# A change to a kernel

A Trainium2 kernel in raw Bass for eight cores. Each change is traced through the code before it is run; then its result is given, and at the end why.

## The inputs

From the reference program:

~~~python
kernel_name = 'mk_seq_preln_d1_jaxref_2048_32a997'
def setup_inputs(seed: int = 0):
    np.random.seed(seed)
    _w = jnp.asarray
    def _L0_attn_setup():
        import jax, jax.numpy as jnp
        import numpy as np
        D_MODEL = 2048
        D_INNER = 4096
        LN_EPS = 1e-05
        key = jax.random.key(seed)
        k1, k2, k3, k4 = jax.random.split(key, 4)
        B, S = (2, 4096)
        x = jax.random.normal(k1, (B, S, D_MODEL), dtype=jnp.float32)
        gamma = jnp.ones((D_MODEL,), dtype=jnp.float32)
        beta = jnp.zeros((D_MODEL,), dtype=jnp.float32)
        W_in = jax.random.normal(k2, (2 * D_INNER, D_MODEL), dtype=jnp.float32) * 0.02
        W_out = jax.random.normal(k3, (D_MODEL, D_INNER), dtype=jnp.float32) * 0.02
        dt_min, dt_max = (0.001, 0.1)
        dt = jax.random.uniform(k4, (D_INNER,), dtype=jnp.float32) * (dt_max - dt_min) + dt_min
        return {'x': x, 'gamma': gamma, 'beta': beta, 'W_in': W_in, 'W_out': W_out, 'dt': dt}
    _L0_attn_in = _L0_attn_setup()
    def _L0_ffn_setup():
        import jax, jax.numpy as jnp
        import numpy as np
        DIM = 2048
        HID = 5632
        ZERO_POINT = 128.0
        def _qlinear(x, wq, scale):
            W = (wq.astype(jnp.float32) - ZERO_POINT) * scale[:, None]
            return jnp.einsum('bsd,hd->bsh', x, W)
        key = jax.random.key(seed)
        ks = jax.random.split(key, 7)
        B, S = (4, 2048)
        sg = jax.random.uniform(ks[1], (HID,)) * (0.02 / np.sqrt(DIM)) + 0.0001
        su = jax.random.uniform(ks[3], (HID,)) * (0.02 / np.sqrt(DIM)) + 0.0001
        sd = jax.random.uniform(ks[5], (DIM,)) * (0.02 / np.sqrt(HID)) + 0.0001
        return {'x': jax.random.normal(ks[0], (B, S, DIM), dtype=jnp.float32), 'wq_gate': jax.random.randint(ks[2], (HID, DIM), 0, 256, dtype=jnp.int32), 's_gate': sg, 'wq_up': jax.random.randint(ks[4], (HID, DIM), 0, 256, dtype=jnp.int32), 's_up': su, 'wq_down': jax.random.randint(ks[6], (DIM, HID), 0, 256, dtype=jnp.int32), 's_down': sd}
    _L0_ffn_in = _L0_ffn_setup()
    _d = {
        "L0_attn_x": _L0_attn_in["x"],
        "L0_attn_gamma": _L0_attn_in["gamma"],
        "L0_attn_beta": _L0_attn_in["beta"],
        "L0_attn_W_in": _L0_attn_in["W_in"],
        "L0_attn_W_out": _L0_attn_in["W_out"],
        "L0_attn_dt": _L0_attn_in["dt"],
        "L0_ffn_wq_gate": _L0_ffn_in["wq_gate"],
        "L0_ffn_s_gate": _L0_ffn_in["s_gate"],
        "L0_ffn_wq_up": _L0_ffn_in["wq_up"],
        "L0_ffn_s_up": _L0_ffn_in["s_up"],
        "L0_ffn_wq_down": _L0_ffn_in["wq_down"],
        "L0_ffn_s_down": _L0_ffn_in["s_down"],
    }
    _x0 = _d["L0_attn_x"]
    _d["L0_attn_x"] = jax.random.normal(jax.random.fold_in(jax.random.key(seed), 1), (4, 8192, 2048), dtype=_x0.dtype)
    del _x0
    return _d
~~~

## The kernel

This version passes the check below. Parts that the changes do not touch are left out, as marked.

~~~python
import math
import numpy as np
import concourse.bass as bass
import concourse.mybir as mybir
from concourse.bass_utils import run_bass_kernel_spmd
from concourse.alu_op_type import AluOpType as OP
F32 = mybir.dt.float32
BF16 = mybir.dt.bfloat16
I32 = mybir.dt.int32
AF = mybir.ActivationFunctionType
AX = mybir.AxisListType.X
NCORES = 8
TPC = 4096
T = 1024
HT = 512
NS = TPC // T
D = 2048
ND = 16
NZ = 32
H = 5632
NH = 44
EPS = 1e-5
NWB = 7
NXS = 5
# ... lines 25 to 28 left out
MMT = 0.2155
MAGIC = 0x5F3759DF
class Plan:
# ... lines 32 to 34 left out
    def op(self, eng, key, fn, waits=(), lab=None, sem=None):
        self.n += 1
        self.q[eng].append((key, self.n, fn, tuple(waits), lab, sem))
    def settle(self):
        self.at, cnt = {}, {}
        for eng, ops in self.q.items():
            ops.sort(key=lambda o: (o[0], o[1]))
            for key, n, fn, waits, lab, sem in ops:
                if sem is None and (eng != "pe" or lab is not None):
                    sem_, step = eng, 1
                elif sem is not None:
                    sem_, step = sem, 16
# ... lines 47 to 49 left out
                if lab is not None:
                    assert lab not in self.at, lab
                    self.at[lab] = (sem_, cnt[sem_], key, n)
        self.total = cnt
        for eng, ops in self.q.items():
            for key, n, fn, waits, lab, sem in ops:
                for w in waits:
                    assert self.at[w][2:] < (key, n), (eng, lab, w, key, self.at[w])
    def emit(self, eng, E, sems):
        seen, own = {}, 0
        for key, n, fn, waits, lab, sem in self.q[eng]:
# ... lines 61 to 65 left out
            compute = sem is None and eng in ("dve", "act", "pool")
# ... lines 67 to 70 left out
            if sem is not None:
                ins.then_inc(sems[sem], 16)
            elif eng != "pe" or lab is not None:
                ins.then_inc(sems[eng], 1)
                own += 1
def build_program():
    nc = bass.Bass("TRN2", target_bir_lowering=False, dynamic_dma_scratch_size=4096)
    x_in = nc.dram_tensor("x", [NS, ND, 128, T], F32, kind="ExternalInput")
    xr_in = nc.dram_tensor("xr", [NS, 8, 128, D], F32, kind="ExternalInput")
    idm_in = nc.dram_tensor("idm", [128, 128], F32, kind="ExternalInput")
    out_hbm = nc.dram_tensor("out", [NS, ND, 128, T], F32, kind="ExternalOutput")
    winT = nc.dram_tensor("winT", [2 * NZ, 128, D], F32, kind="ExternalInput")
    woutT = nc.dram_tensor("woutT", [2 * ND, 128, D], F32, kind="ExternalInput")
    wqg = nc.dram_tensor("wqg", [NH, 128, D], I32, kind="ExternalInput")
    wqu = nc.dram_tensor("wqu", [NH, 128, D], I32, kind="ExternalInput")
    wqd = nc.dram_tensor("wqd", [4 * ND, 128, 11 * 128], I32, kind="ExternalInput")
    sg_in = nc.dram_tensor("sgc", [128, NH], F32, kind="ExternalInput")
    su_in = nc.dram_tensor("suc", [128, NH], F32, kind="ExternalInput")
    sd_in = nc.dram_tensor("sdc", [128, ND], F32, kind="ExternalInput")
    gc_in = nc.dram_tensor("gcc", [128, ND], F32, kind="ExternalInput")
    bc_in = nc.dram_tensor("bcc", [128, ND], F32, kind="ExternalInput")
    dtc_in = nc.dram_tensor("dtc", [128, NZ], F32, kind="ExternalInput")
    win_s = nc.dram_tensor("win_s", [2 * NZ, 128, D], BF16, kind="Internal")
# ... lines 94 to 99 stand in the diff
    xc_s = nc.dram_tensor("xc_s", [NS, 8, 128, 7 * HT], BF16, kind="Internal")
    P = Plan()
    import contextlib
    with contextlib.ExitStack() as st:
        def sb(name, shape, dt):
            return st.enter_context(nc.sbuf_tensor(name, shape, dt))
        ar = sb("ar", [128, 68480], BF16)
        wb = [sb(f"wb{i}", [128, D], BF16) for i in range(NWB)]
        xs = [sb(f"xs{i}", [128, T], F32) for i in range(NXS)]
        tbb = sb("tbb", [128, 2 * T], F32)
        tb = [tbb[:, 0:T], tbb[:, T:2 * T]]
        gs = [sb(f"gs{i}", [128, T], F32) for i in range(4)]
        mu = sb("mu", [128, T], F32)
        r1 = sb("r1", [128, T], F32)
        ac = sb("ac", [128, T], F32)
        mr = gs[3]
        ones = sb("ones", [128, 128], F32)
# ... lines 117 to 119 left out
        sdt = sb("sdt", [128, ND], F32)
        gct = sb("gct", [128, ND], F32)
        bct = sb("bct", [128, ND], F32)
        dtw = sb("dtw", [128, NZ], F32)
        sm = sb("sm", [128, 4], F32)
        idf = sb("idf", [128, 128], F32)
        cols = sb("cols", [128, 76], F32)
        pp = [st.enter_context(nc.psum_tensor(f"pp{i}", [128, T], F32)) for i in range(4)]
        xnT = ar[:, 0:ND * T]
        QB, AB, OB = ND * T, 28672, 61440
        def actv(h, lo=0, hi=T):
            return ar[:, AB + h * T + lo:AB + h * T + hi]
        qi_f = [ar[:, QB + i * 4096:QB + (i + 1) * 4096].bitcast(F32) for i in range(NQI)]
        qb = [ar[:, QB + i * 2816:QB + (i + 1) * 2816].bitcast(I32) for i in range(3)]
        qa = [ar[:, QB + 8448 + i * 1408:QB + 8448 + (i + 1) * 1408] for i in range(2)]
        qo = [ar[:, OB + i * 1408:OB + (i + 1) * 1408] for i in range(5)]
        cm = [cols[:, 0:8], cols[:, 8:16]]
        cr = [cols[:, 16:24], cols[:, 24:32]]
        cv, cy, ct = cols[:, 32:40], cols[:, 40:48], cols[:, 48:56]
        vp = [cols[:, 56:64], cols[:, 64:72]]
        cp = cols[:, 72:76]
        xnat = [ar[:, AB + t * 4096:AB + (t + 1) * 4096].bitcast(F32) for t in range(8)]
        xnn = [x[:, :].bitcast(BF16) for x in (xs[0], xs[1], xs[2], xs[3], tb[0], tb[1], ac, r1)]
        idb = gs[3][:, 512:576].bitcast(BF16)
        dmb = [gs[3][:, 0:128], gs[3][:, 128:256]]
        bnb = gs[3][:, 256:280]
        mv = gs[3][:, 288:304]
        def xc(i, k):
            o = (k * 7 + i - 1) * HT
            return ar[:, o:o + HT]
        def xq(i):
            return tbb[:, (i - 1) * HT // 2:i * HT // 2].bitcast(BF16)
        def ax(i, j):
            o = AB + ((i - 1) * NJ + j) * HT
# ... lines 154 to 160 stand in the diff
                     + [f"xl{i}" for i in range(NXS)] + [f"xw{i}" for i in range(NXS)])
        sems = {n: st.enter_context(nc.semaphore("s_" + n)) for n in sem_names}
        P.op("pool", -1001, lambda E: E.dma_start(dtw[:, :], dtc_in[:, :]), lab="cdw", sem="cdw")
        consts = [(idf, idm_in), (gct, gc_in), (bct, bc_in), (sgt, sg_in), (sut, su_in), (sdt, sd_in)]
        for i, (t_, h_) in enumerate(consts):
            P.op("pool", -1000 + i, lambda E, t_=t_, h_=h_: E.dma_start(t_[:, :], h_[:, :]),
                 lab="cst" if i == len(consts) - 1 else None, sem="cst")
        P.op("dve", -1000, lambda E: E.memset(ones[:, :], 1.0 / D), lab="ones")
        P.op("dve", -999, lambda E: E.memset(m128[:, :], -128.0), lab="m128")
        P.op("act", -99, lambda E: E.activation(idb, idf[:, :], AF.Copy), ["cst"], "idb")
        dps = pp[0]
        P.op("dve", -98, lambda E: E.tensor_reduce(sm[:, 0:1], dtw[:, :], AX, OP.min), ["cdw"], "dtm0")
        P.op("pe", -97, lambda E: E.matmul(dps[0:1, 0:128], sm[:, 0:1], idf[:, :], start=True, stop=True), ["dtm0", "cst"], "dtrow")
        P.op("dve", -54.4, lambda E: E.tensor_reduce(sm[0:1, 2:3], dps[0:1, 0:128], AX, OP.min), ["dtrow"], "dtm1")
        P.op("pe", -54.3, lambda E: E.matmul(dps[:, 256:257], ones[0:1, :], sm[0:1, 2:3], start=True, stop=True), ["dtm1", "ones"], "dtall")
        P.op("dve", -53.4, lambda E: E.tensor_single_scalar(sm[:, 1:2], dps[:, 256:257], float(D), OP.mult), ["dtall"], "dtmin")
        P.op("act", -53.3, lambda E: E.activation(dtw[:, :], dtw[:, :], AF.Exp, scale=-1.0, bias=sm[:, 1:2]), ["dtmin"], "dtex")
        P.op("dve", -52.4, lambda E: E.tensor_reduce(sm[:, 2:3], dtw[:, :], AX, OP.add), ["dtex"], "dts0")
        P.op("pe", -52.3, lambda E: E.matmul(dps[:, 260:261], ones[:, :], sm[:, 2:3], start=True, stop=True), ["dts0"], "dtsum")
        P.op("dve", -20.5, lambda E: E.reciprocal(sm[:, 3:4], dps[:, 260:261]), ["dtsum"], "dtrec")
        P.op("dve", -20.4, lambda E: E.tensor_scalar(dtw[:, :], dtw[:, :], sm[:, 3:4], 1.0 / D, OP.mult, OP.mult), (), "dtw")
        clock = {"t": 0.0, "u": 0}
        free = {}
        def unit(dur):
            u = clock["u"]
            clock["u"] += 1
            t = clock["t"]
            clock["t"] = t + dur
            return u, t, t + dur
        slabs = []
        def slab_use(src, n, kept, t0, t1, last):
            slabs.append((src, n, kept, t0, t1, last))
            return len(slabs) - 1
        def mm_unit(parts, moving, mwait):
            nk = sum(p[3] for p in parts)
            u, t0, t1 = unit(2 * nk * MMT)
            ps = pp[u % 4]
            t = t0
            done = 0
            for kind, idx, k0, n in parts:
                te = t + 2 * n * MMT
                g = slab_use({"win": win_s, "wout": wout_s}[kind][idx], D, [f"st:{kind}:{idx}"], t, te, f"su{len(slabs)}")
                for j in range(n):
                    for hf in range(2):
                        k = k0 + j
                        waits = [f"sl{g}"] if j == 0 and hf == 0 else []
                        if done == 0 and hf == 0 and u >= 4:
                            waits.append(free[u - 4])
                        if hf == 0 and mwait(k) is not None:
                            waits.append(mwait(k))
                        last = j == n - 1 and hf == 1
                        P.op("pe", t + (2 * j + hf) * MMT,
                             lambda E, ps=ps, hf=hf, g=g, j=j, k=k, a=done == 0, z=done == nk - 1: E.matmul(
                                 ps[:, hf * HT:(hf + 1) * HT], wb[g % NWB][:, j * 128:(j + 1) * 128],
                                 moving(k, hf), start=a, stop=z),
                             waits, f"su{g}" if last else None)
                    done += 1
                t = te
            return u, ps, f"su{g}", t1
        phase = {"two": False}
        sets = {"v": 0}
        set_free = {}
        def take_set():
            v = sets["v"]
            sets["v"] = v + 1
            if v >= 3:
                return v, pp[v % 3], set_free[v - 3]
            return v, pp[v % 3], [free[max(u for u in free if u % 4 == v % 3)]]
        def release(u, lab):
            if phase["two"]:
# ... lines 231 to 250 stand in the diff
        def place_streams():
            jobs.sort(key=lambda j: j[:2])
            freed = []
            for i, (t, _, src, waits, use) in enumerate(jobs):
                s = i % NXS
                tl = t - 25.0
                w = list(waits)
                if i >= NXS:
                    labs, tf = freed[i - NXS]
                    w += labs if isinstance(labs, list) else [labs]
# ... lines 261 to 282 stand in the diff
                    P.op("dve", t, lambda E: E.tensor_tensor(xs[s][:, :], xs[s][:, :], mu[:, :], OP.subtract),
                         [ld, f"{tag}mu"], f"{tag}c{c}")
                    P.op("act", t + .5, lambda E: E.activation(xs[s][:, :], xs[s][:, :], AF.Square), [f"{tag}c{c}"], f"{tag}q{c}")
                    if c == 0:
                        P.op("dve", t + 3, lambda E: E.tensor_copy(ac[:, :], xs[s][:, :]), [f"{tag}q{c}"], f"{tag}v{c}")
                    else:
                        P.op("dve", t + 3, lambda E: E.tensor_tensor(ac[:, :], ac[:, :], xs[s][:, :], OP.add),
                             [f"{tag}q{c}"], f"{tag}v{c}")
                    return f"{tag}v{c}", t + 3
# ... lines 292 to 317 stand in the diff
                hold = {}
                def one(i, sl, ld, t_, k=k, hold=hold, h=0):
                    hold[h] = sl
                    c = 2 * (k % 2) + h
                    P.op("act", t_ + h * .1, lambda E: E.activation(xs[sl][:, :], xs[sl][:, :], AF.Identity, accum_out=cp[:, c:c + 1]),
                         [ld], f"ss{s}:{k}:{h}")
                    if h == 1:
                        P.op("dve", t_ + 3.0, lambda E: E.tensor_scalar(nm[:, k:k + 1], cp[:, c - 1:c], cp[:, c:c + 1], -1.0 / D,
                                                                      OP.add, OP.mult), [f"ss{s}:{k}:1"], f"nm{s}:{k}")
                        for g in range(2):
                            z = hold[g]
                            P.op("act", t_ + 6.0 + g * .1, lambda E, z=z, g=g: E.activation(
                                xs[z][:, :], xs[z][:, :], AF.Square, bias=nm[:, k:k + 1], accum_out=vp[g][:, k:k + 1]),
                                [f"nm{s}:{k}"], f"sv{s}:{k}:{g}")
                    return f"sv{s}:{k}:{h}", t_ + 6.2
                stream(t + k * dt - .001, xr_in[s, k, :, 0:T], ["T0"], one)
                stream(t + k * dt, xr_in[s, k, :, T:D], ["T0"], lambda i, sl, ld, t_, one=one: one(i, sl, ld, t_, h=1))
            t += 7 * dt + 9.0
# ... lines 336 to 359 stand in the diff
                    return f"xn{s}:{c}", t + 1
                return f
            for c in range(ND):
                stream(t + c * dt, x_in[s, c], [], use(c))
        xp = [gs[0], gs[1]]
        xp_free = [[], []]
        def ln2_apply(s, t0, dt, zdone):
            for k in range(8):
                t = t0 + k * dt
                for i in range(2):
                    sl = i
                    c = k + 8 * i
                    P.op("sp", t - .55 * dt + i * .1, lambda E, sl=sl, c=c: E.dma_start(xp[sl][:, :], x2_s[s, c]),
                         [f"x2w{s}:{c}"] + xp_free[sl], f"xp{s}:{c}", f"xp{sl}")
# ... lines 374 to 380 stand in the diff
                P.op("act", t + 2.1, lambda E, x=x22, k=k: E.activation(xc(5, k), x, AF.Copy), [f"xh{s}:{k + 8}"], f"xa{s}:{k}")
                for n, (i, p, q, op_) in enumerate([(1, x11, x22, OP.add), (3, x12, x22, OP.subtract), (4, x21, x11, OP.subtract),
                                                    (6, x11, x12, OP.add), (7, x21, x22, OP.add)]):
                    P.op("dve", t + .5 + n * .01, lambda E, i=i, p=p, q=q, op_=op_, k=k: E.tensor_tensor(xc(i, k), p, q, op_),
                         zdone, f"xv{s}:{k}" if n == 4 else None)
                for i in range(2):
                    xp_free[i] = [f"xv{s}:{k}", f"xa{s}:{k}"]
        def ln2_keep(s, t0, dt):
            for k in range(8):
                t = t0 + k * dt
                hold = {}
                def first(i, sl, ld, t_, k=k, hold=hold):
                    hold["a"] = (sl, ld)
                    return [f"xv{s}:{k}", f"xa{s}:{k}"], t_ + .5 * dt
                def second(i, sl, ld, t_, k=k, hold=hold):
                    tiles = [hold["a"], (sl, ld)]
# ... lines 397 to 403 stand in the diff
                    P.op("act", t_ + .2 * dt, lambda E: E.activation(xq(2), x11, AF.Copy), [f"xh{s}:{k}"] + kept)
                    P.op("act", t_ + .23 * dt, lambda E: E.activation(xq(5), x22, AF.Copy), [f"xh{s}:{k + 8}"], f"xa{s}:{k}")
                    for n, (i, p, q, op_) in enumerate([(1, x11, x22, OP.add), (3, x12, x22, OP.subtract), (4, x21, x11, OP.subtract),
                                                        (6, x11, x12, OP.add), (7, x21, x22, OP.add)]):
                        P.op("dve", t_ + (.2 + n * .05) * dt, lambda E, i=i, p=p, q=q, op_=op_: E.tensor_tensor(xq(i), p, q, op_),
                             kept, f"xv{s}:{k}" if n == 4 else None)
                    P.op("pool", t_ + .5 * dt, lambda E: E.dma_start(xc_s[s, k], tbb[:, 0:7 * HT // 2].bitcast(BF16)),
                         [f"xv{s}:{k}", f"xa{s}:{k}"], f"xcw{s}:{k}", f"xv{k % 2}")
                    return [f"xv{s}:{k}", f"xa{s}:{k}"], t_ + .5 * dt
                stream(t - .001, x2_s[s, k], [f"x2w{s}:{k}"], first)
                stream(t, x2_s[s, k + 8], [f"x2w{s}:{k + 8}"], second)
        def ln2_load(s, t, dt, w):
            for k in range(8):
                P.op("sp", t + k * dt, lambda E, k=k: E.dma_start(ar[:, k * 7 * HT:(k + 1) * 7 * HT], xc_s[s, k]),
                     w + [f"xcw{s}:{k}"], f"xk{s}:{k}", f"xk{k}")
        q_freed = []
        def staging(t, src):
# ... lines 421 to 428 left out
            P.op("sp", tl, lambda E: E.dma_start(qi_f[s], src), ws, f"q{i}", f"qi{s}")
            return qi_f[s], f"q{i}"
        MS = [(0, 5), (0, 2), (1, 5), (1, 2), (0, 1), (1, 1), (0, 3), (0, 4), (1, 3), (1, 4), (0, 6), (0, 7), (1, 6), (1, 7)]
        groups = [("gu", p, g) for p in range(NP2) for g in range(2)] + [("dn", q * NDP + d, 0) for q in range(2) for d in range(NDP)]
        def stored(kind, a, g, i):
            return f"st:{kind}:{a}:{g}:{i}"
        def dst_of(kind, a, g, i):
            if kind == "gu":
# ... lines 437 to 442 left out
        def convert(j, t, dt):
            kind, a, g = groups[j]
# ... lines 445 to 455 left out
            before = {0: ["c6"], 1: ["c7"], 2: ["c6"], 3: ["c2"]}
            for m, b in enumerate([0, 3, 1, 2]):
                N = 4 * j + m
                tc = t + m * .25 * dt
                lab = f"{name[b]}:{j}"
# ... lines 461 to 532 left out
        def first_half(h, by_dve, t_col, t_norm, t_tr):
            lo = 4 * h
# ... lines 535 to 549 left out
            for c in range(ND):
                ps = pp[c % 4][:, HT:T]
                w = [f"xn0:{h}:{c - 4}"] if c >= 4 else ([f"xn0:0:{12 + c}"] if h else [])
                for i in range(4):
                    P.op("pe", t_tr + c * .45 + i * .1, lambda E, ps=ps, i=i, c=c: E.matmul(
                        ps[:, i * 128:(i + 1) * 128], xnn[lo + i][:, c * 128:(c + 1) * 128], idb, start=True, stop=True),
                        w + ["idb"] + [f"nz{t}" for t in range(lo, lo + 4)] if i == 0 else [], f"tr{h}:{c}" if i == 3 else None)
                dst = xnT[:, c * T + h * HT:c * T + (h + 1) * HT]
                if c % 2:
                    P.op("dve", t_tr + c * .45 + .4, lambda E, ps=ps, dst=dst, c=c: E.tensor_scalar(
                        dst, ps, gct[:, c:c + 1], bct[:, c:c + 1], OP.mult, OP.add), [f"tr{h}:{c}", "cst"], f"xn0:{h}:{c}")
                else:
                    P.op("act", t_tr + c * .45 + .4, lambda E, ps=ps, dst=dst, c=c: E.activation(
                        dst, ps, AF.Identity, scale=gct[:, c:c + 1], bias=bct[:, c:c + 1]), [f"tr{h}:{c}", "cst"], f"xn0:{h}:{c}")
# ... lines 564 to 571 left out
        P.op("pe", -11.9, lambda E: E.matmul(pp[0][:, HT:HT + 128], idb, idb, start=True, stop=True), ["xn0:0:12"], "T0")
        first = []
        for i in range(4):
            u, _, _ = unit(0)
            d = 16 * MMT
            g = slab_use(win_s[i], D, [f"st:win:{i}"], i * d, 21.5 + (i + 1) * d, f"su{len(slabs)}")
            for hf in range(2):
                for k in range(ND):
                    t = (21.5 if hf else 0.0) + i * d + k * MMT
                    w = [f"xn0:{hf}:{k}"] if i == 0 else []
                    if (i, hf, k) == (0, 0, 0):
                        w.append("dtrec")
                    if k == 0:
                        w += [f"xn0:1:{12 + i}"] if hf else [f"sl{g}"]
                    last = k == ND - 1
                    P.op("pe", t, lambda E, u=u, g=g, hf=hf, k=k: E.matmul(
                        pp[u][:, hf * HT:(hf + 1) * HT], wb[g % NWB][:, k * 128:(k + 1) * 128], xnT[:, k * T + hf * HT:k * T + (hf + 1) * HT],
                        start=k == 0, stop=k == ND - 1), w, (f"su{g}" if hf else f"h0:{i}") if last else None)
# ... lines 590 to 623 stand in the diff
                z_last[s] = gu[2]
            to0 = clock["t"]
            if nxt:
                ln1_apply(s + 1, to0 + 9.0, 12.0, [z_last[s]])
            for d in range(ND):
                u, ps, lab, t1 = mm_unit([("wout", 2 * d, 0, 16), ("wout", 2 * d + 1, 16, 16)], a_moving,
# ... lines 630 to 637 stand in the diff
                            P.op("dve", t + 6.4, lambda E: E.tensor_copy(tb[1], xs[sl][:, :]), [f"asw{s - 1}"] if s else [f"tr1:{ND - 1}"], f"as{s}:{d}")
                        else:
                            P.op("dve", t + 6.4, lambda E: E.tensor_tensor(tb[1], tb[1], xs[sl][:, :], OP.add), (), f"as{s}:{d}")
                        P.op("pool", t + 5.7, lambda E: E.dma_start(x2_s[s, d], xs[sl][:, :]), [f"x2{s}:{d}"],
                             f"x2w{s}:{d}", f"xw{sl}")
                        if d == ND - 1:
                            P.op("pool", t + 7.0, lambda E: E.dma_start(acc_s[s], tb[1]), [f"as{s}:{d}"], f"asw{s}", "aw")
                        return [f"x2w{s}:{d}", f"as{s}:{d}"], t + 13.0
                    return f
                stream(t1 - 5.0, x_in[s, d], [], use())
                free[u] = f"x2{s}:{d}"
            s_out_last[s] = lab
            if s:
                conv_at += [(tz0 + 12.0 * (s == 1), to0, 18 if s == NS - 1 else 17)]
                if nxt:
                    conv_at += [(to0, clock["t"], 4)]
            if s == NS - 1:
# ... lines 655 to 663 left out
        phase["two"] = True
        last_gate = f"ac{NS - 1}:{NZ - 1}:1"
        RT = [gs[0][:, 0:HT], gs[0][:, HT:T], gs[1][:, 0:HT], gs[1][:, HT:T]]
        r_free = [[last_gate] for _ in range(4)]
        r_rot = [0]
        z_free = [[free[max(u for u in free if u % 4 == 3)]] for _ in range(2)]
        u11, g12, g21, g11 = gs[2][:, 0:HT], gs[2][:, HT:T], gs[3][:, 0:HT], gs[3][:, HT:T]
        def duo(tag, nk, late, moving, mwait, slab_of):
            sets_ = [take_set() for _ in range(2)]
# ... lines 673 to 685 left out
            for n in range(14):
                key, src, ncol, kept, off, opens, closes = slab_of(n, *MS[n])
# ... lines 688 to 696 left out
            for n, k0, k1 in runs:
# ... lines 698 to 701 left out
                sl, off = first[n, "g"]
                for k in range(k0, k1):
                    w = list(mwait(i, k))
# ... lines 705 to 770 left out
        def dn_duo(s, q, w):
# ... lines 772 to 775 left out
            def mwait(i, k):
                return [(f"ca{s}:" if i in (2, 5) else f"cv{s}:") + str(q * NJ + k)]
            X, Y, R, te = duo(tag, NJ, w == 0, ax, mwait, slab_of)
            dst = y_s if q == 0 else out_hbm
            for g in range(2):
                d = 2 * w + g
                r, ri = R[g]
                lo, hi = slice(0, HT), slice(HT, T)
                def rows(dd, first, early, late, g=g, r=r, d=d):
                    src = x2_s[s, dd] if q == 0 else y_s[s, dd]
                    kept = f"x2w{s}:{dd}" if q == 0 else f"yw{s}:{dd}"
                    sd = sdt[:, dd:dd + 1]
                    def use(i, sl, ld, t):
                        def add(at, half, ps, ws, lab):
                            v = xs[sl][:, half]
                            P.op("dve", at, lambda E: E.scalar_tensor_tensor(v, ps, sd, v, OP.mult, OP.add), ws, lab)
                        add(te[g, 1] + .4 + .1 * (dd >= 8), first, r, [ld, f"rr{tag}:{g}", "cst"], f"pr{tag}:{dd}")
                        (eh, eb, el, em), (lh, lb, ll, lm) = early, late
                        add(te[g, em] + .1, eh, eb, [f"m{tag}:{g}:{em}"], el)
                        add(te[g, lm] + .1, lh, lb, [f"m{tag}:{g}:{lm}"], ll)
                        done = f"{'yw' if q == 0 else 'ow'}{s}:{dd}"
                        P.op("pool", te[g, lm] + .6, lambda E: E.dma_start(dst[s, dd], xs[sl][:, :]), [ll], done, f"xw{sl}")
                        return done, te[g, lm] + 8.0
                    stream(te[g, 1] + .3 + .01 * (dd >= 8), src, [kept], use)
                rows(d, lo, (hi, X[g], f"e12{tag}:{g}", 3), (lo, Y[g], f"e11{tag}:{g}", 7))
                rows(d + 8, hi, (lo, Y[g], f"e21{tag}:{g}", 4), (hi, X[g], f"e22{tag}:{g}", 6))
                r_free[ri] = [f"pr{tag}:{d + 8}"]
            return f"m{tag}:1:7"
        xp_free[0] = xp_free[1] = [last_gate]
# ... lines 805 to 811 stand in the diff
            tag = f"f{s + 1}"
            src = [x2_s[s + 1, c] for c in range(ND)] if nxt else None
            wx = lambda c, s=s: [f"x2w{s + 1}:{c}"]
# ... lines 815 to 834 stand in the diff
        for i in range(direct):
            bf, n, kept, t0, t1, last = slabs[i]
            src = winT[i] if i < 2 * NZ else woutT[i - 2 * NZ]
            t = t0 - 14.0
            view, ld = staging(t, src)
            slot = wb[i % NWB]
            w = [ld] + ([slabs[i - NWB][5]] + slabs[i - NWB][2] if i >= NWB else [])
            if i % 2:
                P.op("act", t, lambda E, slot=slot, view=view: E.activation(slot[:, :], view, AF.Copy, bias=0.0, scale=1.0),
                     w, f"sl{i}")
            else:
                P.op("dve", t, lambda E, slot=slot, view=view: E.tensor_copy(slot[:, :], view), w, f"sl{i}")
            q_freed.append((f"sl{i}", t))
            P.op("pool", t + 1, lambda E, bf=bf, slot=slot: E.dma_start(bf, slot[:, :]), [f"sl{i}"], kept[0], f"ws{i % NWB}")
        for g in range(direct, len(slabs)):
            src, n, kept, t0, t1, last = slabs[g]
            before = slabs[g - NWB]
            w = [before[5]] + kept + (before[2] if g - NWB < direct else [])
            P.op("sp", before[4] + .001, lambda E, g=g, src=src, n=n: E.dma_start(wb[g % NWB][:, 0:n], src),
                 w, f"sl{g}", f"wb{g % NWB}")
        place_streams()
        P.settle()
        with nc.Block() as blk:
            @blk.gpsimd
            def _(e):
                for s in sems.values():
                    e.sem_clear(s)
        with nc.Block() as blk:
            @blk.sync
            def _(e):
                P.emit("sp", e, sems)
            @blk.tensor
            def _(e):
                P.emit("pe", e, sems)
            @blk.vector
            def _(e):
                P.emit("dve", e, sems)
            @blk.scalar
            def _(e):
                P.emit("act", e, sems)
            @blk.gpsimd
            def _(e):
# ... lines 877 to 917 left out
~~~

## The check

Each version is built for the chip and then run in the instruction-level simulator with its race detector on. The run must end, and the outputs must be finite and agree with the reference within bounds. A version can fail by a data race, a semaphore race, a deadlock, NaN or inf, wrong values, a read of memory that it has not written, or a refusal by the build. The simulator fills memory that was never written with NaN and refuses most reads of bytes that still belong to an earlier tile.

## Change 1, to the kernel above

~~~diff
--- before.py
+++ after.py
@@ -94,6 +94,8 @@
     wout_s = nc.dram_tensor("wout_s", [2 * ND, 128, D], BF16, kind="Internal")
     wgu_s = nc.dram_tensor("wgu_s", [NP2, 7, 128, D], BF16, kind="Internal")
     wdn_s = nc.dram_tensor("wdn_s", [2 * NDP, 7, 128, NJ * 128], BF16, kind="Internal")
+    vec_s = nc.dram_tensor("vec_s", [NS, 32, 128], F32, kind="Internal")
+    vec2_s = nc.dram_tensor("vec2_s", [NS, 16, 128], F32, kind="Internal")
     acc_s = nc.dram_tensor("acc_s", [NS, 128, T], F32, kind="Internal")
     x2_s = nc.dram_tensor("x2_s", [NS, ND, 128, T], F32, kind="Internal")
     y_s = nc.dram_tensor("y_s", [NS, ND, 128, T], F32, kind="Internal")
@@ -154,7 +156,7 @@
             return ar[:, o:o + HT]
         def gh(i):
             return gs[i // 2][:, (i % 2) * HT:(i % 2 + 1) * HT]
-        sem_names = (["pe", "dve", "act", "pool", "cst", "cdw", "aw", "al"] + [f"xi{i}" for i in range(8)]
+        sem_names = (["pe", "dve", "act", "pool", "cst", "cdw", "aw", "al", "vo", "vmu", "vr", "vs", "vmr"] + [f"xi{i}" for i in range(8)]
                      + [f"wb{i}" for i in range(NWB)] + [f"ws{i}" for i in range(NWB)]
                      + [f"qi{i}" for i in range(NQI)] + [f"qb{i}" for i in range(3)] + [f"qs{i}" for i in range(5)]
                      + [f"xp{i}" for i in range(2)] + [f"xk{i}" for i in range(8)] + ["xv0", "xv1"]
@@ -231,20 +233,32 @@
                 set_free[u] = [lab]
             else:
                 free[u] = lab
-        def stat_unit(src_label):
+        def pe_slot(dur):
             if phase["two"]:
                 u, ps, w = take_set()
                 t0 = clock["t"]
-                t1 = clock["t"] = t0 + 8 * MMT
+                clock["t"] = t0 + dur
             else:
-                u, t0, t1 = unit(8 * MMT)
+                u, t0, _ = unit(dur)
                 ps, w = pp[u % 4], ([free[u - 4]] if u >= 4 else [])
-            name = f"sm{src_label}"
-            for hf in range(2):
-                P.op("pe", t0 + hf, lambda E, ps=ps, hf=hf: E.matmul(
-                    ps[:, hf * HT:(hf + 1) * HT], ones[:, :], ac[:, hf * HT:(hf + 1) * HT], start=True, stop=True),
-                    [src_label, "ones"] + w if hf == 0 else [], name if hf == 1 else None)
-            return u, ps, name, t1 + 1
+            return u, ps, w, t0
+        def column_sums(src_label, dst, lab):
+            u, ps, w, t0 = pe_slot(2.0)
+            for j in range(8):
+                P.op("pe", t0 + .2 * j, lambda E, j=j: E.matmul(ps[:, j:j + 1], ac[:, j * 128:(j + 1) * 128], ones[:, 0:1], start=True, stop=True),
+                     [src_label, "ones"] + w if j == 0 else [], f"pe{lab}" if j == 7 else None)
+            P.op("dve", t0 + 2.1, lambda E: E.tensor_copy(dst, ps[:, 0:8]), [f"pe{lab}"], lab)
+            release(u, lab)
+            return t0 + 2.1
+        def rows_out(lab, src, n, rows, dst, w):
+            u, ps, wp, t0 = pe_slot(.6)
+            P.op("pe", t0, lambda E: E.matmul(ps[0:n, 0:128], src, idf[:, :], start=True, stop=True), w + wp, f"pt{lab}")
+            P.op("act", t0 + .7, lambda E: E.activation(rows[0:n, :], ps[0:n, 0:128], AF.Copy), [f"pt{lab}"], f"pr{lab}")
+            release(u, f"pr{lab}")
+            P.op("pool", t0 + 1.2, lambda E: E.dma_start(dst, rows[0:n, :]), [f"pr{lab}"], f"vo{lab}", "vo")
+            return t0 + 1.2
+        def spread(lab, t, dst, src, sem, w):
+            P.op("sp", t, lambda E: E.dma_start(dst[:, :], src.rearrange("a p -> (a p)").unsqueeze(0).broadcast_to([128, T])), w, lab, sem)
         jobs = []
         def stream(t, src, waits, use):
             jobs.append((t, len(jobs), src, waits, use))
@@ -261,22 +275,36 @@
                     tl = min(max(tl, tf + 0.001), t - .5)
                 P.op("sp", tl, lambda E, s=s, src=src: E.dma_start(xs[s][:, :], src), w, f"x{i}", f"xl{s}")
                 freed.append(use(i, s, f"x{i}", t))
-        def rsqrt(ve, y, t, lab, w=()):
-            yi = y[:, :].bitcast(I32)
-            P.op("dve", t, lambda E: E.tensor_single_scalar(yi, ve[:, :].bitcast(I32), 1, OP.logical_shift_right))
+        def newton(v, y, c, t, w, lab):
+            yi = y.bitcast(I32)
+            P.op("dve", t, lambda E: E.tensor_single_scalar(yi, v.bitcast(I32), 1, OP.logical_shift_right), w)
             P.op("dve", t + .01, lambda E: E.tensor_scalar(yi, yi, -1.0, float(MAGIC), OP.mult, OP.add))
             for i in range(3):
-                P.op("dve", t + .1 + i / 10, lambda E: E.tensor_tensor(tb[0][:, :], y[:, :], y[:, :], OP.mult), w)
-                P.op("dve", t + .13 + i / 10, lambda E: E.scalar_tensor_tensor(
-                    tb[0][:, :], tb[0][:, :], -0.5, ve[:, :], OP.mult, OP.mult))
-                P.op("dve", t + .16 + i / 10, lambda E: E.scalar_tensor_tensor(
-                    y[:, :], tb[0][:, :], 1.5, y[:, :], OP.add, OP.mult), (), lab if i == 2 else None)
+                P.op("dve", t + .02 + i / 30, lambda E: E.tensor_tensor(c, y, y, OP.mult))
+                P.op("dve", t + .03 + i / 30, lambda E: E.scalar_tensor_tensor(c, c, -0.5, v, OP.mult, OP.mult))
+                P.op("dve", t + .04 + i / 30, lambda E: E.scalar_tensor_tensor(y, c, 1.5, y, OP.add, OP.mult), (), lab if i == 2 else None)
         def acc_load(s, t, w):
             P.op("sp", t, lambda E: E.dma_start(ac[:, :], acc_s[s]), [f"asw{s}"] + w, f"alf{s}", "al")
-        def ln_mean(tag):
-            u, ps, lab, t1 = stat_unit(f"al{tag}")
-            P.op("act", t1 + .1, lambda E: E.activation(mu[:, :], ps[:, :], AF.Identity), [lab], f"{tag}mu")
-            release(u, f"{tag}mu")
+        def ln2_tiles():
+            if phase["two"]:
+                return tbb[:, 1792:1824], tbb[:, 1824:1952]
+            return tb[0][:, 0:32], tb[0][:, 128:256]
+        def ln2_mean(tag):
+            vc, _ = ln2_tiles()
+            column_sums(f"al{tag}", vc[:, 0:8], f"cm{tag}")
+        def ln2_mean_out(s, tag, w):
+            vc, rt = ln2_tiles()
+            t = rows_out(f"m{tag}", vc[:, 0:8], 8, rt, vec2_s[s, 0:8], [f"cm{tag}"])
+            spread(f"{tag}mu", t + 8.0, mu, vec2_s[s, 0:8], "vmu", [f"vom{tag}"] + w)
+        def ln2_var(tag):
+            vc, _ = ln2_tiles()
+            t = column_sums(f"{tag}v{ND - 1}", vc[:, 16:24], f"cv{tag}")
+            P.op("dve", t + .1, lambda E: E.tensor_single_scalar(vc[:, 16:24], vc[:, 16:24], EPS, OP.add))
+            newton(vc[:, 16:24], vc[:, 8:16], vc[:, 24:32], t + .2, (), f"cr{tag}")
+        def ln2_var_out(s, tag, w):
+            vc, rt = ln2_tiles()
+            t = rows_out(f"r{tag}", vc[:, 8:16], 8, rt, vec2_s[s, 8:16], [f"cr{tag}"])
+            spread(f"{tag}r1", t + 8.0, r1, vec2_s[s, 8:16], "vr", [f"vor{tag}"] + w)
         def ln_var(tag, t, dt, src, w):
             def use(c):
                 def f(i, s, ld, t):
@@ -292,26 +320,12 @@
                 return f
             for c in range(ND):
                 stream(t + c * dt, src[c], w(c), use(c))
-        def ln_rstd(tag, w=()):
-            u, ps, lab, t1 = stat_unit(f"{tag}v{ND - 1}")
-            P.op("dve", t1 + .1, lambda E: E.tensor_single_scalar(ac[:, :], ps[:, :], EPS, OP.add), [lab], f"{tag}ve")
-            release(u, f"{tag}ve")
-            rsqrt(ac, r1, t1 + 1, f"{tag}r1", w)
-            return t1 + 8
         def ln1_columns(s, lo, hi, t, w, later):
             v, c = cv[:, lo:hi], ct[:, lo:hi]
-            def newton(v, y, t, w, lab):
-                yi = y.bitcast(I32)
-                P.op("dve", t, lambda E: E.tensor_single_scalar(yi, v.bitcast(I32), 1, OP.logical_shift_right), w)
-                P.op("dve", t + .01, lambda E: E.tensor_scalar(yi, yi, -1.0, float(MAGIC), OP.mult, OP.add))
-                for i in range(3):
-                    P.op("dve", t + .02 + i / 30, lambda E: E.tensor_tensor(c, y, y, OP.mult))
-                    P.op("dve", t + .03 + i / 30, lambda E: E.scalar_tensor_tensor(c, c, -0.5, v, OP.mult, OP.mult))
-                    P.op("dve", t + .04 + i / 30, lambda E: E.scalar_tensor_tensor(y, c, 1.5, y, OP.add, OP.mult), (), lab if i == 2 else None)
             P.op("dve", t, lambda E: E.tensor_scalar(vp[0][:, lo:hi], v, 1.0 + EPS, EPS * EPS, OP.mult, OP.add), w)
-            newton(vp[0][:, lo:hi], cy[:, lo:hi], t + .01, (), f"col{s}:{lo}")
+            newton(vp[0][:, lo:hi], cy[:, lo:hi], c, t + .01, (), f"col{s}:{lo}")
             P.op("dve", later, lambda E: E.tensor_single_scalar(v, v, EPS, OP.add))
-            newton(v, cr[s % 2][:, lo:hi], later + .01, (), None)
+            newton(v, cr[s % 2][:, lo:hi], c, later + .01, (), None)
         def ln1_stats(s, t, dt):
             nm = cm[s % 2]
             for k in range(8):
@@ -336,24 +350,20 @@
             P.op("dve", t, lambda E: E.tensor_tensor(cv, vp[0], vp[1], OP.add), [f"sv{s}:7:1"])
             P.op("dve", t + .01, lambda E: E.tensor_single_scalar(cv, cv, 1.0 / D, OP.mult))
             ln1_columns(s, 0, 8, t + .02, (), t + 7.0)
-        def spread(name, col, dst, sign, before, w=()):
-            u, t0, t1 = unit(8 * .27)
-            ps = pp[u % 4]
-            P.op("dve", t0 - 6.0, lambda E: E.tensor_tensor(
-                tb[0].rearrange("p (a b) -> p a b", a=8), idf[:, :].unsqueeze(1).to_broadcast([128, 8, 128]),
-                col.unsqueeze(2).to_broadcast([128, 8, 128]), OP.mult), list(before) + list(w), f"dg{name}")
-            for j in range(8):
-                P.op("pe", t0 + j * .27, lambda E, j=j: E.matmul(ps[:, j * 128:(j + 1) * 128], ones[:, :],
-                                                                tb[0][:, j * 128:(j + 1) * 128], start=True, stop=True),
-                     [f"dg{name}", "ones", free[u - 4]] if j == 0 else [], f"sp{name}" if j == 7 else None)
-            P.op("act", t1 + .1, lambda E: E.activation(dst[:, :], ps[:, :], AF.Identity, scale=sign * float(D)), [f"sp{name}"], f"bc{name}")
-            free[u] = f"bc{name}"
-            return [f"sp{name}"]
+        def ln1_gather(s, t):
+            vc = tb[0][:, 0:32]
+            nm, r = cm[s % 2], cr[s % 2]
+            P.op("dve", t, lambda E: E.tensor_single_scalar(vc[:, 0:8], nm, -1.0, OP.mult), ["tr1:15"] if s == 0 else [])
+            P.op("dve", t + .01, lambda E: E.tensor_copy(vc[:, 8:16], cy))
+            P.op("dve", t + .02, lambda E: E.tensor_single_scalar(vc[:, 16:24], r, 1.0, OP.add))
+            P.op("dve", t + .03, lambda E: E.tensor_tensor(vc[:, 24:32], vc[:, 0:8], r, OP.mult), (), f"vc{s}")
+        def ln1_out(s):
+            return rows_out(f"a{s}", tb[0][:, 0:32], 32, tb[0][:, 128:256], vec_s[s], [f"vc{s}"])
         def ln1_apply(s, t, dt, zdone):
             def use(c):
                 def f(i, sl, ld, t):
-                    P.op("dve", t, lambda E: E.tensor_tensor(xs[sl][:, :], xs[sl][:, :], mu[:, :], OP.subtract), [ld, f"bcmu{s}"])
-                    P.op("dve", t + .1, lambda E: E.tensor_tensor(xs[sl][:, :], xs[sl][:, :], r1[:, :], OP.mult), [f"bcr{s}"], f"xm{s}:{c}")
+                    P.op("dve", t, lambda E: E.tensor_tensor(xs[sl][:, :], xs[sl][:, :], mu[:, :], OP.subtract), [ld, f"mu{s}"])
+                    P.op("dve", t + .1, lambda E: E.tensor_tensor(xs[sl][:, :], xs[sl][:, :], r1[:, :], OP.mult), [f"r12{s}"], f"xm{s}:{c}")
                     P.op("act", t + 1, lambda E: E.activation(xnT[:, c * T:(c + 1) * T], xs[sl][:, :], AF.Identity,
                                                               scale=gct[:, c:c + 1], bias=bct[:, c:c + 1]),
                          [f"xm{s}:{c}", "cst"] + zdone, f"xn{s}:{c}")
@@ -374,7 +384,7 @@
                     P.op("dve", t + i * .2, lambda E, sl=sl: E.tensor_tensor(xp[sl][:, :], xp[sl][:, :], mu[:, :], OP.subtract),
                          [f"xp{s}:{c}"])
                     P.op("dve", t + .1 + i * .2, lambda E, sl=sl: E.tensor_tensor(xp[sl][:, :], xp[sl][:, :], r1[:, :], OP.mult),
-                         [], f"xh{s}:{c}")
+                         [f"f{s}r1"], f"xh{s}:{c}")
                 a, b = xp
                 x11, x12, x21, x22 = a[:, 0:HT], a[:, HT:T], b[:, 0:HT], b[:, HT:T]
                 P.op("act", t + 2, lambda E, x=x11, k=k: E.activation(xc(2, k), x, AF.Copy), [f"xh{s}:{k}"] + zdone)
@@ -397,7 +407,7 @@
                     for n, (z, l) in enumerate(tiles):
                         P.op("dve", t_ + n * .06 * dt, lambda E, z=z: E.tensor_tensor(xs[z][:, :], xs[z][:, :], mu[:, :], OP.subtract), [l])
                         P.op("dve", t_ + (n * .06 + .03) * dt, lambda E, z=z: E.tensor_tensor(xs[z][:, :], xs[z][:, :], r1[:, :], OP.mult),
-                             [], f"xh{s}:{k + 8 * n}")
+                             [f"f{s}r1"], f"xh{s}:{k + 8 * n}")
                     a, b = xs[tiles[0][0]], xs[tiles[1][0]]
                     x11, x12, x21, x22 = a[:, 0:HT], a[:, HT:T], b[:, 0:HT], b[:, HT:T]
                     kept = [f"xcw{s}:{k - 1}"] if k else []
@@ -590,34 +600,42 @@
             first.append((u, pp[u], (f"h0:{i}", f"su{g}"), ((i + 1) * d, 21.5 + (i + 1) * d)))
         clock["t"] = 21.5 + 64 * MMT
         conv_at = []
-        sp_last = []
         for s in range(NS):
             tz0 = clock["t"] if s else 0.0
             nxt = s + 1 < NS
             step = 2 * 32 * MMT
             if nxt:
                 ln1_stats(s + 1, tz0 + 40.0, 38.0)
+                ln1_gather(s + 1, tz0 + 40.0 + 7 * 38.0 + 9.0 + 8.0)
+                if s == 0:
+                    ln1_gather(0, 63.0)
             else:
                 acc_load(0, tz0 + 2.0, [f"x2{s - 1}:{ND - 1}"])
-                ln_var("f0", tz0 + 35.0, 18.0, [x2_s[0, c] for c in range(ND)], lambda c: [f"x2w0:{c}"])
+                ln_var("f0", tz0 + 58.0, 16.0, [x2_s[0, c] for c in range(ND)], lambda c: [f"x2w0:{c}"])
             for e in range(NZ):
                 if s == 0 and e < 2:
                     gate_block(0, e, first[2 * e], first[2 * e + 1])
                     continue
+                if s == 0 and e == 6:
+                    ln1_out(0)
+                if nxt and e == 25:
+                    t = ln1_out(s + 1)
+                    was = [f"xm{s}:15"] if s else ["tr1:15"]
+                    spread(f"mu{s + 1}", t + 8.0, mu, vec_s[s + 1, 0:8], "vmu", [f"voa{s + 1}"] + was)
+                    spread(f"r12{s + 1}", t + 8.1, r1, vec_s[s + 1, 8:16], "vr", [f"voa{s + 1}"] + was)
                 if not nxt and e == 1:
-                    ln_mean("f0")
+                    ln2_mean("f0")
+                if not nxt and e == 2:
+                    ln2_mean_out(0, "f0", [f"xm{s}:15"])
                 if not nxt and e == 25:
-                    ln_rstd("f0")
-                if e == 26:
-                    P.op("dve", clock["t"] - 7.0, lambda E, s=s: E.tensor_single_scalar(ct, cr[s % 2], 1.0, OP.add))
-                    sp_last = spread(f"s{s}", ct, ac, 1.0, sp_last)
+                    ln2_var("f0")
+                if not nxt and e == 26:
+                    ln2_var_out(0, "f0", [f"xm{s}:15"])
                 if e == 27:
-                    P.op("dve", clock["t"] - 7.0, lambda E, s=s: E.tensor_tensor(ct, cr[s % 2], cm[s % 2], OP.mult))
-                    sp_last = spread(f"mr{s}", ct, mr, -1.0, sp_last)
-                if e == 28 and nxt:
-                    sp_last = spread(f"mu{s + 1}", cm[(s + 1) % 2], mu, -1.0, sp_last)
-                if e == 29 and nxt:
-                    sp_last = spread(f"r{s + 1}", cy, r1, 1.0, sp_last)
+                    t = clock["t"]
+                    was = [f"voa{s}"] + ([f"x2{s - 1}:15"] if s else ["tr1:15"])
+                    spread(f"S{s}", t, ac, vec_s[s, 16:24], "vs", was + ([] if nxt else ["pecvf0"]))
+                    spread(f"MR{s}", t + .1, mr, vec_s[s, 24:32], "vmr", was)
                 zu = mm_unit([("win", 2 * e, 0, 16)], z_moving, lambda k: f"xn{s}:{k}" if s else None)
                 gu = mm_unit([("win", 2 * e + 1, 0, 16)], z_moving, lambda k: None)
                 gate_block(s, e, zu, gu)
@@ -630,8 +648,8 @@
                                          lambda k: f"ac{s}:{k}:1")
                 def use(d=d, ps=ps, lab=lab, s=s):
                     def f(i, sl, ld, t):
-                        P.op("dve", t, lambda E: E.tensor_tensor(xs[sl][:, :], xs[sl][:, :], ac[:, :], OP.mult), [ld, f"bcs{s}"])
-                        P.op("dve", t + .1, lambda E: E.tensor_tensor(xs[sl][:, :], xs[sl][:, :], mr[:, :], OP.subtract), [f"bcmr{s}"])
+                        P.op("dve", t, lambda E: E.tensor_tensor(xs[sl][:, :], xs[sl][:, :], ac[:, :], OP.mult), [ld, f"S{s}"])
+                        P.op("dve", t + .1, lambda E: E.tensor_tensor(xs[sl][:, :], xs[sl][:, :], mr[:, :], OP.subtract), [f"MR{s}"])
                         P.op("dve", t + 5.2, lambda E: E.tensor_tensor(xs[sl][:, :], xs[sl][:, :], ps[:, :], OP.add),
                              [lab], f"x2{s}:{d}")
                         if d == 0:
@@ -805,7 +823,6 @@
         ln2_apply(0, conv_to + 16.0, 24.0, [z_last[NS - 1]] + conv_done)
         gates = [f"x2{NS - 1}:{ND - 1}"]
         war = [s_out_last[NS - 1]] + kept_done
-        tb_free = sp_last + [f"asw{NS - 1}"]
         r_free[:] = [xp_free[0]] * 4
         for s in range(NS):
             nxt = s + 1 < NS
@@ -815,20 +832,23 @@
             for q in range(2):
                 t0 = clock["t"]
                 if nxt and q == 0:
-                    acc_load(s + 1, t0 + .5, [f"f{s}r1" if s else f"x2{NS - 1}:{ND - 1}"])
-                    ln_var(tag, t0 + 32.0, 13.0, src, wx)
+                    acc_load(s + 1, t0 + .5, [f"pecvf{s}", f"x2{NS - 1}:{ND - 1}"])
+                    ln_var(tag, t0 + 76.0, 10.4, src, wx)
                 if nxt and q == 1:
                     ln2_keep(s + 1, t0 + 4.0, 29.0)
                 for j in range(NJ):
                     if nxt and j == 1 and q == 0:
-                        ln_mean(tag)
+                        ln2_mean(tag)
+                    if nxt and j == 2 and q == 0:
+                        ln2_mean_out(s + 1, tag, [f"xh{s}:15"])
                     gates, zl = gu_pair(s, q, j, gates, war)
                 if nxt and q == 1:
                     ln2_load(s + 1, clock["t"] + 1.0, 12.0, [zl])
                 for w in range(NDP // 2):
+                    if nxt and q == 0 and w == 0:
+                        ln2_var(tag)
                     if nxt and q == 0 and w == 1:
-                        ln_rstd(tag, tb_free)
-                        tb_free = [f"xcw{s + 1}:7"]
+                        ln2_var_out(s + 1, tag, [f"xh{s}:15"])
                     dl = dn_duo(s, q, w)
                 war = [dl]
         direct = 2 * NZ + 2 * ND
~~~

### Trace

1. Hunks in order.
 - DRAM tensors `vec_s [NS,32,128]` and `vec2_s [NS,16,128]` are added.
 - Semaphores `vo`, `vmu`, `vr`, `vs`, `vmr` are added.
 - `stat_unit` becomes `pe_slot`, `column_sums`, `rows_out` and a DMA-based `spread`.
 - `rsqrt` and `ln_mean` become a column `newton` and the `ln2_*` helpers, with scratch in `tb[0]`, or in `tbb[:,1792:1952]` in phase two.
 - `ln_rstd` and the diagonal `spread` go; `ln1_gather` and `ln1_out` come in, using `tb[0][:,0:32]` and `tb[0][:,128:256]`.
 - Wait labels change to `mu{s}`, `r12{s}`, `S{s}`, `MR{s}`, `f{s}r1`.
 - The main loop is rescheduled, and `sp_last` and `tb_free` are removed.

2. Arithmetic of the columns. `column_sums` uses `ac[:, j*128:(j+1)*128]` as stationary and `ones[:,0:1]` (1/D) as moving, so output partition p, column j holds the mean for token j*128+p. `rows_out` multiplies by `idf`, giving row j, column p. `rearrange("a p -> (a p)")` restores j*128+p. Shapes are 128x8 and up to 32x128, each inside one PSUM bank. Each matmul has start and stop, so nothing accumulates across the eight columns. `ones` and `idf` are both written before use. Closed.

3. Signs. `cm` holds minus the mean (`-1.0 / D`). The old code spread `cm` with sign -1 for `mu`, and `cr*cm` with sign -1 for `mr`. The new code takes `vc[:,0:8] = -nm` and `vc[:,24:32] = vc[:,0:8]*r`, the same values. Rows 8:16 are `cy`, loaded to `r1`; rows 16:24 are `r + 1.0`, loaded to `ac`. These match `spread(f"S...")` and its neighbours.

4. Are label keys in order?
 - A block is 2*32*0.2155 = 13.8. For s=0, e=6 stands at 35.3+4*13.8 = 90.5, after `ln1_gather(0, 63.0)`.
 - `ln1_gather(1)` is at 40+266+17 = 323; e=25 is at about 353.
 - For s=3, `f0mu` has key about 29.6+9.2 = 38.8, before 58. `f0` variance ends near 58+240+3 = 301, before e=25 at about 348.
 These keys are consistent. Phase-two pair durations are left out.

5. Semaphore `vo`: does a shared count confuse a wait? For s=0, `voa0` reaches 16 and `voa1` reaches 32. On SP, `spread(mu1)` at T25+9.2 waits for 32, which needs both DMAs complete; `S0` at about T25+28 waits for 16 afterwards. For s=3, `vorf0` follows the variance pass, which waits on `f0mu`, which waited on `vomf0`. No wait is met by a mixed count.

6. Loads into `mu`, `r1`, `ac`, `mr`.
 - `mu1` and `r121` wait for `tr1:15`, so PE has finished with `xnn[7]` (which is `r1`). Later ones wait for `xm{s}:15`, or in phase two for `xh{s}:15`, the last reader.
 - `S{s}` waits for `x2{s-1}:15`, and for `pecvf0` in the last slab, the last PE read of `ac`.
 - `mr` is `gs[3]`, holding `idb`. `tr1:15` sits on the in-order PE queue with the other `idb` readers. Closed on the printed users; the gate code is left out.

7. Reuse of the column tile `tb[0][:,0:32]`. `pta0` reads it at e=6 and `ln1_gather(1)` rewrites it on DVE at 323. DVE presumably consumes later PE results in the gate blocks, whose code is left out. No finding.

8. Reuse of the row tile `tb[0][0:32,128:256]`. Who protects the DMA's source?
 - Writer: `P.op("act", t0 + .7, ... E.activation(rows[0:n, :], ps[0:n, 0:128], AF.Copy), [f"pt{lab}"], ...)`. Its only listed wait is on PE.
 - Reader: `P.op("pool", t0 + 1.2, ... E.dma_start(dst, rows[0:n, :]), [f"pr{lab}"], f"vo{lab}", "vo")`.
 First trip: `ln1_out(0)` at s=0, e=6 issues DMA `voa0`, which reads the tile. Second trip: `ln1_out(1)` at s=0, e=25 runs `pra1` on ScalarE into the same bytes. The chain before it is `pra1` <- `pta1` <- `vc1` plus `free[u-4]`; `vc1` comes from `cm`, `cr`, `cy` on DVE.

9. Does anything on that chain wait for `voa0`? Its waiters are `S0` and `MR0`, issued at e=27 of s=0, two blocks after `pra1`. `mu1` and `r121` wait for `voa1`, which itself follows `pra1`. No printed line gives PE, DVE or ScalarE knowledge of `voa0` before e=25. The Trainium skill ("DMA: Bandwidth & Descriptors") says the ordering available is the completion semaphore. The roughly 260 us gap makes physical overlap unlikely but is not an order. This is an unordered write against a DMA read in SBUF.

10. Later trips of that tile. Before `pra2`, DVE has waited `mu1` and ScalarE has waited `xm1:c`, so `voa1` is ordered. `prrf0` is ordered after `vomf0` through `f0mu` and the variance pass. Only the first reuse is open here.

11. Phase-two scratch `tbb[:,1792:1824]` and `tbb[:,1824:1952]`. `xq(7)` ends at 7*256 = 1792, so there is no clash with the kept products. But `tb[1]` is columns 1024:2048, and `asw3` is a DMA that reads all of it (`E.dma_start(acc_s[s], tb[1])`). The first phase-two write is `tensor_copy` to `vc[:,0:8]` for `f1`.

12. What orders `asw3` before it? `acc_load(1)` waits for `asw1`, `pecvf0` and `x23:15`; `x23:15` precedes that DMA. The removed `tb_free = sp_last + [f"asw{NS - 1}"]` carried exactly this wait into `ln_rstd`, ahead of `ln2_keep(1)`. Now `ln2_keep(1)` at k=0 has `kept = []`, and `xq(5)` at columns 1024:1280 is also written with no listed wait for `asw3`. The printed waiter of `asw3` is `acc_load(3)`, much later. The code in the left-out lines after the last slab could hold another wait; none is printed.

13. The other half of the removed list, `xcw{s+1}:7`, concerns `tbb` reuse from one kept slab to the next. `ln2_load` waits for every `xcw` on SP, and its `xk` labels presumably gate matmuls whose results DVE consumes before the next keep. That half appears covered.

14. Weighing. Values, shapes, keys and counts hold. Two DMA sources are overwritten without a completion wait: the row tile between `voa0` and `pra1`, met first and seen in printed lines, and `tb[1]` after `asw3`, whose wait the diff deletes. A detector working from ordering should report the first at s=0, e=25. The remaining doubt is whether the left-out emit and gate lines supply an order, or whether only overlap in simulated time is reported. The forecast is a data race.

Verdict before the run: it fails with a data race (chance of passing: 24 in 100).

### Result

The version failed with a data race.

~~~text
RaceCondition: Single-core race (core 0)
WRITE(tbb) without proper synchronization with prior op READ(tbb) that updates s_aw to 64, but this WRITE only waited on s_aw >= 48. The prior op is SDMA packets on SWDGE queue 0 (qPoolDynamic) engines 0,1,2,3,4,5,6,7,8,9,10,11,12,13,14,15 (#596 on engine 0).
Prior Instruction I-55024 :  PL DMACopy out=[dt.float32@acc_s_set+393216:[[1024, 128], [1, 1024]]] in=[dt.float32@tbb_set+1024:[[2048, 128], [1, 1024]]] queue=qPoolDynamic mode=Copy oob_is_err=True cce_op=AluOpType.bypass single_packet=False ant_dge_precooked=False  update:S[s_aw]+=16
Current Instruction I-41064 : DVE TensorCopy out=[dt.float32@tbb_set+1792:[[2048, 128], [1, 8]]] in=[dt.float32@pp2_set:[[1024, 128], [1, 8]]]  update:S[s_dve]++1
~~~

## Trying a fix

Steps 11 and 12 found it. `s_aw` 64 is `asw3`, whose read starts at column 1024; DVE waited only for 48, `asw2`. The write at 1792 is `cmf1`, before `ln2_keep`, so `cmf1` takes the lost wait. The slip in steps 8 and 9 is mended too.

~~~diff
--- before.py
+++ after.py
@@ -243,10 +243,10 @@
                 ps, w = pp[u % 4], ([free[u - 4]] if u >= 4 else [])
             return u, ps, w, t0
-        def column_sums(src_label, dst, lab):
+        def column_sums(src_label, dst, lab, after=()):
             u, ps, w, t0 = pe_slot(2.0)
             for j in range(8):
                 P.op("pe", t0 + .2 * j, lambda E, j=j: E.matmul(ps[:, j:j + 1], ac[:, j * 128:(j + 1) * 128], ones[:, 0:1], start=True, stop=True),
                      [src_label, "ones"] + w if j == 0 else [], f"pe{lab}" if j == 7 else None)
-            P.op("dve", t0 + 2.1, lambda E: E.tensor_copy(dst, ps[:, 0:8]), [f"pe{lab}"], lab)
+            P.op("dve", t0 + 2.1, lambda E: E.tensor_copy(dst, ps[:, 0:8]), [f"pe{lab}"] + list(after), lab)
             release(u, lab)
             return t0 + 2.1
@@ -292,5 +292,5 @@
         def ln2_mean(tag):
             vc, _ = ln2_tiles()
-            column_sums(f"al{tag}", vc[:, 0:8], f"cm{tag}")
+            column_sums(f"al{tag}", vc[:, 0:8], f"cm{tag}", [f"asw{NS - 1}"] if phase["two"] else [])
         def ln2_mean_out(s, tag, w):
             vc, rt = ln2_tiles()
@@ -359,5 +359,5 @@
             P.op("dve", t + .03, lambda E: E.tensor_tensor(vc[:, 24:32], vc[:, 0:8], r, OP.mult), (), f"vc{s}")
         def ln1_out(s):
-            return rows_out(f"a{s}", tb[0][:, 0:32], 32, tb[0][:, 128:256], vec_s[s], [f"vc{s}"])
+            return rows_out(f"a{s}", tb[0][:, 0:32], 32, tb[0][:, 128:256], vec_s[s], [f"vc{s}"] + ([f"voa{s - 1}"] if s else []))
         def ln1_apply(s, t, dt, zdone):
             def use(c):
~~~

DVE waits for `s_aw` 64 before the first phase-two write into `tbb`, and the later row-tile and `xq` writes follow that copy. `asw3` has key t1 + 2.0, before `cmf1`, which follows the whole `j == 0` pair; a wait in `acc_load` at t0 + .5 could break the key assertion. `voa0` also precedes `pta1`, so no cycle arises. The remaining risk is a second fault in later phase-two reuse that this race hid; the printed chains cover it. Chance of passing: 83 in 100.

The patched version passed the check.

The pass confirms that the wait on `asw3` removes the reported race and that the new waits keep key order; the patched version was not run on a chip. The copy's wait cures the fault. "The slip in steps 8 and 9 is mended too" is false: that pair already had an order, so the wait in `ln1_out` is redundant and untested alone. "Follows the whole `j == 0` pair" rests on left-out `gu_pair` lines. "The printed chains cover it" says too much: the reuse of `tbb` by the next kept slab, as in step 13, also rests on left-out lines.

## Why change 1 failed

An author orders a later write after a DMA's read through a completion semaphore, as the Trainium skill's page "DMA: Bandwidth & Descriptors" has it. Change 1 gave `cmf1` scratch at column 1792, inside the `tb[1]` that `asw3` reads, and deleted the wait for `asw3`. Before the change, `tb_free = sp_last + [f"asw{NS - 1}"]` gave `ln_rstd` this wait before `ln2_keep(1)` wrote `tb[1]`, and the mean used no `tbb` scratch.

On a chip. It has the same missing order and could store wrong sums in `acc_s[3]`. The intervening work makes an actual overlap unlikely (not run).

The trace in hindsight. Step 12 reached the reported fault, but step 14 ranked another first.

Step 9 is false: "No printed line gives PE, DVE or ScalarE knowledge of `voa0` before e=25". In the `direct` loop, ScalarE's copy for slab 49, key about 332, waits for slab 42's Pool store, key about 285. That store is queued long after `voa0` (about 92), and `pra1` comes after 352. Within one ring a later packet's write comes after an earlier packet's read, and both DMAs split 16 ways. Step 9's "This is an unordered write against a DMA read in SBUF" and step 10's "Only the first reuse is open here" fall with it.

Step 14's "Two DMA sources are overwritten without a completion wait" should therefore count one unordered source, and its "A detector working from ordering should report the first at s=0, e=25" is false too. The failing run reported the later `cmf1` write and not `pra1`, which agrees. The patched version adds a wait there, so its pass does not test the point.

Steps 7 and 13 rested on "presumably" and left-out lines.

To carry over. When a change moves scratch into part of a buffer that a DMA still reads and deletes a wait list, check that the new first writer is ordered after that DMA's last read, by its completion or by another chain. Before calling another such pair open, look for a wait on a later DMA of the same queue that covers the same engines.
